# A change to a kernel

A Trainium2 kernel in Tile for eight cores. Each change is traced through the code before it is run; then its result is given, and at the end why.

## The inputs

From the reference program:

~~~python
kernel_name = 'mk_early_fusion_d1_tok_img1024_r4_e52a6f'
~~~

The reference program's inputs, by name, type and shape, before any split over the cores:

~~~text
x: bfloat16 [32, 3, 64, 64]
txt: bfloat16 [32, 128, 256]
L0_tok_W: bfloat16 [256, 768]
L0_tok_b: bfloat16 [256]
L0_tok_pos_emb: bfloat16 [16, 256]
L0_attn_time_decay: bfloat16 [256]
L0_attn_time_first: bfloat16 [256]
L0_attn_time_mix: bfloat16 [256]
L0_attn_Wk: bfloat16 [256, 256]
L0_attn_Wv: bfloat16 [256, 256]
L0_attn_Wr: bfloat16 [256, 256]
L0_attn_Wo: bfloat16 [256, 256]
L0_ffn_w_gate: bfloat16 [768, 256]
L0_ffn_w_up: bfloat16 [768, 256]
L0_ffn_w_down: bfloat16 [256, 768]
~~~

## The kernel

This version passes the check below.

~~~python
from concourse import mybir
from concourse.dve_ops import TENSOR_TENSOR_REDUCE_ADD_MAX, TENSOR_TENSOR_REDUCE_MULT_MAX
from concourse.libnrt import CoreAddress, get_dma_mask_from_physical, logical_to_physical_core_id
F32 = mybir.dt.float32
BF16 = mybir.dt.bfloat16
I16 = mybir.dt.int16
U16 = mybir.dt.uint16
I32 = mybir.dt.int32
ACT = mybir.ActivationFunctionType
ALU = mybir.AluOpType
AX = mybir.AxisListType
ENG = mybir.EngineType
ALL = ("core_a", "core_b", "hbm")
GROUPS = [list(range(8))]
QMAX = 32767.0
FLOOR = QMAX * 1e-12
NP = [128, 128, 128, 128, 64]
CHIP = 8
ARMS = 256
def input_shard_spec():
    return {
        "x": (ALL, None, None, None),
        "txt": (ALL, None, None),
        "L0_ffn_w_gate": (ALL, None),
        "L0_ffn_w_up": (ALL, None),
        "L0_ffn_w_down": (ALL, None),
    }
def kernel(tc, ins, outs):
    with tc.sbuf_pool(name="sb", bufs=1) as sb, tc.psum_pool(name="ps", bufs=1) as ps:
        with tc.manual_schedule(engines={ENG.PE, ENG.Activation, ENG.DVE, ENG.Pool, ENG.SP}):
            body(tc, ins, outs[0], sb, ps)
def body(tc, ins, out, sb, ps):
    nc = tc.nc
    V, S, G, T = nc.vector, nc.scalar, nc.gpsimd, nc.tensor
    x, txt = ins["x"], ins["txt"]
    def pair_f(n, bank):
        return ps.tile([128, 2, 512], F32, name=n, offset=bank * 2048)
    def bank_f(n, bank):
        return ps.tile([128, 512], F32, name=n, offset=bank * 2048)
    def bank_bf(n, bank):
        return ps.tile([128, 1024], BF16, name=n, offset=bank * 2048)
    wev = sb.tile([128, 8, 576], BF16, name="wev")
    evx = sb.tile([1, 8, 1], F32, name="evx")
    evf = sb.tile([1, 8, 4], F32, name="evf")
    fev = [sb.tile([128 if i < 4 else 64, 8, 256], BF16, name=f"fev{i}") for i in range(5)]
    txt_sb = sb.tile([128, 4, 256], BF16, name="txt_sb")
    x_sb = sb.tile([48, 1024], BF16, name="x_sb")
    wt_sb = sb.tile([128, 2, 768], BF16, name="wt_sb")
    pos_sb = sb.tile([16, 256], BF16, name="pos_sb")
    bias_sb = sb.tile([1, 256], BF16, name="bias_sb")
    par_sb = sb.tile([6, 128], BF16, name="par_sb")
    wa_sb = sb.tile([128, 4, 2, 256], BF16, name="wa_sb")
    wf_sb = sb.tile([128, 768], BF16, name="wf_sb")
    def load(dst, src):
        nc.sync.dma_start(out=dst, in_=src)
    def load_wa(i, n):
        load(wa_sb[:, i], ins[n][:, :].rearrange("(a p) c -> p a c", p=128))
    id_b = sb.tile([128, 128], BF16, name="id_b")
    G.memset(id_b[:], 0.0)
    G.affine_select(
        out=id_b[:], in_=id_b[:], compare_op=ALU.not_equal, fill=1.0, base=0,
        pattern=[[-1, 128]], channel_multiplier=1,
    )
    load(txt_sb[:], txt[:, :, :].rearrange("b p d -> p b d"))
    load(x_sb[:], x[:, :, :, :].rearrange("b c (y r) w -> (b c y) (r w)", r=16))
    load(wt_sb[:], ins["L0_tok_W"][:, :].rearrange("(a p) f -> p a f", p=128))
    for i, n in ((2, "L0_attn_time_mix"), (0, "L0_attn_time_decay"), (1, "L0_attn_time_first")):
        G.dma_start(out=par_sb[2 * i : 2 * i + 2, :], in_=ins[n][:].rearrange("(o p) -> o p", p=128))
    load_wa(0, "L0_attn_Wk")
    load(pos_sb[:], ins["L0_tok_pos_emb"][:, :])
    load(bias_sb[:], ins["L0_tok_b"][:].rearrange("(o d) -> o d", o=1))
    load_wa(1, "L0_attn_Wv")
    load_wa(2, "L0_attn_Wr")
    load(wf_sb[0:96, 0:256], ins["L0_ffn_w_gate"][:, :])
    load(wf_sb[0:96, 256:512], ins["L0_ffn_w_up"][:, :])
    load(wf_sb[96:128, :], ins["L0_ffn_w_down"][:, :])
    load_wa(3, "L0_attn_Wo")
    S.preload_act_table_set("natural_log_exp_and_others")
    def const(shape, dt, val, nm):
        t = sb.tile(shape, dt, name=nm)
        V.memset(t[:], val)
        return t
    ones_q = const([1, 128], F32, 1.0 / QMAX, "ones_q")
    ones_b = const([1, 64], BF16, 1.0, "ones_b")
    wz = const([128, 512], BF16, 0.0, "wz")
    def warm(nm, bank, n, rhs, lhs=None):
        pj = bank_f(f"warm_{nm}", bank)
        for _ in range(n):
            T.matmul(pj[:, 0 : rhs.shape[-1]], (wz if lhs is None else lhs)[:, 0:128], rhs, start=True, stop=True)
    warm("a", 7, 9, wz[:])
    epsk = const([128, 1], F32, 1e-16, "epsk")
    c60 = const([128, 1], F32, 60.0, "c60")
    c40 = const([128, 1], F32, 40.0, "c40")
    eps_sb = const([128, 1], F32, 1e-5, "eps_sb")
    xT = sb.tile([128, 2, 4, 145], BF16, name="xT")
    yk = sb.tile([128, 2, 4, 145], F32, name="yk")
    ykv = sb.tile([128, 2, 4, 145], F32, name="ykv")
    xn = sb.tile([128, 5, 256], F32, name="xn")
    xmx = const([128, 6], F32, 0.0, "xmx")
    V.memset(xmx[:, 5:6], FLOOR)
    for t in (xT, yk, ykv):
        V.memset(t[:, :, :, 0:1], 0.0)
    V.memset(wf_sb[0:96, 512:768], 0.0)
    id_f = sb.tile([128, 128], F32, name="id_f")
    G.tensor_copy(id_f[:], id_b[:])
    sel = sb.tile([16, 4, 16], BF16, name="sel")
    G.tensor_copy(sel[:], id_b[0:16, 0:16].unsqueeze(1).to_broadcast([16, 4, 16]))
    dec = sb.tile([128, 2, 4, 145], F32, name="dec")
    G.memset(dec[:], 1.0)
    G.memset(dec[:, :, :, 0:1], 0.0)
    class LN:
        def __init__(self, nm):
            self.mv = sb.tile([128, 5, 2], F32, name=f"mv_{nm}")
            self.st = sb.tile([128, 5, 6], F32, name=f"st_{nm}")
            self.rs = sb.tile([128, 5], F32, name=f"rs_{nm}")
            self.nb = sb.tile([128, 5], F32, name=f"nb_{nm}")
        def stats(self, i, ap):
            V.bn_stats(self.st[0 : NP[i], i, :], ap)
        def aggr(self, i):
            V.bn_aggr(self.mv[0 : NP[i], i, :], self.st[0 : NP[i], i, :])
        def rstd(self, a, b):
            n = NP[a]
            S.activation(self.rs[0:n, a:b], self.mv[0:n, a:b, 1], ACT.Ln, bias=eps_sb[0:n])
            S.activation(self.rs[0:n, a:b], self.rs[0:n, a:b], ACT.Exp, scale=-0.5)
        def nbias(self, a, b):
            n = NP[a]
            V.scalar_tensor_tensor(self.nb[0:n, a:b], self.mv[0:n, a:b, 0], -1.0, self.rs[0:n, a:b], ALU.mult, ALU.mult)
        def apply(self, eng, i, dst, ap):
            n = NP[i]
            if eng is S:
                S.activation(dst, ap, ACT.Identity, scale=self.rs[0:n, i : i + 1], bias=self.nb[0:n, i : i + 1])
            else:
                eng.tensor_scalar(dst, ap, self.rs[0:n, i : i + 1], self.nb[0:n, i : i + 1], ALU.mult, ALU.add)
    c7 = 1.0 / 7.0
    M = 12582912.0
    wmax = sb.tile([128, 24], F32, name="wmax")
    ws = sb.tile([128, 24], F32, name="ws")
    we = sb.tile([128, 24], F32, name="we")
    wd = sb.tile([128, 24], F32, name="wd")
    wr = sb.tile([128, 24], F32, name="wr")
    wq = sb.tile([128, 768], F32, name="wq")
    wqb = sb.tile([128, 768], BF16, name="wqb")
    def blk(t):
        return t[:].rearrange("p (n k) -> p n k", k=32)
    def bcol(t):
        return t[:].unsqueeze(2).to_broadcast([128, 24, 32])
    def dequant():
        V.tensor_reduce(wmax[:], blk(wf_sb), AX.X, ALU.max, apply_absolute_value=True)
        yield
        V.tensor_scalar_mul(ws[:], wmax[:], c7)
        yield
        for last in range(2):
            V.scalar_tensor_tensor(we[:], ws[:], 8.0, wmax[:], ALU.mult, ALU.subtract)
            yield
            V.tensor_tensor(we[:], ws[:], we[:], ALU.subtract)
            yield
            if not last:
                V.scalar_tensor_tensor(ws[:], we[:], c7, ws[:], ALU.mult, ALU.add)
                yield
        V.scalar_tensor_tensor(wd[:], wmax[:], -0.5714285714 * 2.0**-24, we[:], ALU.mult, ALU.is_gt)
        V.tensor_scalar_max(ws[:], ws[:], 1e-12)
        yield
        V.tensor_scalar(wd[:], wd[:], -(2.0**-15), 1.0, ALU.mult, ALU.add)
        V.reciprocal(wr[:], ws[:])
        yield
        V.tensor_tensor(wr[:], wr[:], wd[:], ALU.mult)
        yield
        V.tensor_tensor(blk(wq), blk(wf_sb), bcol(wr), ALU.mult)
        yield
        V.tensor_scalar(wq[:], wq[:], 192.0, M - 192.0, ALU.add, ALU.add)
        yield
        G.tensor_scalar(wq[:], wq[:], -M, 1.0, ALU.add, ALU.mult)
        yield
        G.tensor_tensor(blk(wqb), blk(wq), bcol(ws), ALU.mult)
    deq = dequant()
    ln1 = LN("a")
    xh = sb.tile([128, 5, 256], BF16, name="xh")
    for b in range(4):
        ln1.stats(b, txt_sb[:, b, :])
        if b:
            ln1.aggr(b - 1)
    xr = sb.tile([48, 4, 256], BF16, name="xr")
    V.tensor_copy(
        xr[:].rearrange("p n (y q) -> p n y q", q=16), x_sb[:].rearrange("p (y n q) -> p n y q", n=4, q=16)
    )
    ln1.aggr(3)
    ln1.rstd(0, 4)
    pxp = bank_bf("pxp", 6)
    for h in range(2):
        for nx in range(4):
            q = (h * 4 + nx) * 48
            T.transpose(pxp[:, q : q + 48], xr[:, nx, h * 128 : h * 128 + 128], id_b[0:48, 0:48])
    ptw = [bank_bf(f"ptw{h}", h) for h in range(2)]
    for half in range(2):
        for k in range(3):
            f = half * 3 + k
            for a in range(2):
                T.transpose(ptw[half][:, k * 256 + a * 128 : k * 256 + a * 128 + 128], wt_sb[:, a, f * 128 : f * 128 + 128], id_b[:])
    pp = bank_bf("pp", 5)
    T.transpose(pp[:, 0:6], par_sb[:], id_b[0:6, 0:6])
    def pta_transposes(c):
        pt = bank_bf(f"pta{c}", 2 + c)
        for i in range(3):
            for a in range(2):
                T.transpose(pt[:, i * 256 + a * 128 : i * 256 + a * 128 + 128], wa_sb[:, i, a, c * 128 : c * 128 + 128], id_b[:])
        return pt[:, 0:768].rearrange("p (i o) -> p i o", i=3)
    pT = sb.tile([128, 6, 64], BF16, name="pT")
    for c in range(3):
        for h in range(2):
            V.tensor_copy(
                pT[:, 2 * c + h, :].rearrange("p (b y n) -> p b y n", b=4, y=4),
                pxp[:, h * 192 : h * 192 + 192].rearrange("p (n b c y) -> p c b y n", n=4, b=4, c=3)[:, c],
            )
        if c == 0:
            ln1.nbias(0, 4)
    wtT = sb.tile([128, 6, 256], BF16, name="wtT")
    S.copy(wtT[:, 0:3, :], ptw[0][:, 0:768].rearrange("p (k o) -> p k o", k=3))
    V.tensor_copy(wtT[:, 3:6, :], ptw[1][:, 0:768].rearrange("p (k o) -> p k o", k=3))
    ln1.apply(S, 0, xh[:, 0, :], txt_sb[:, 0, :])
    for b in (1, 2, 3):
        ln1.apply(G, b, xh[:, b, :], txt_sb[:, b, :])
    par = sb.tile([128, 6], F32, name="par")
    V.tensor_copy(par[:], pp[:, 0:6])
    next(deq)
    tm = par[:, 4:6]
    tm1 = sb.tile([128, 2], F32, name="tm1")
    V.tensor_scalar(tm1[:], tm, -1.0, 1.0, ALU.mult, ALU.add)
    wm = sb.tile([128, 2, 2, 3, 256], BF16, name="wm")
    def img_matmul(dst, stop):
        for f in range(6):
            T.matmul(dst, pT[:, f], wtT[:, f, :], start=(f == 0), stop=False)
        T.matmul(dst, sel[:].rearrange("p b n -> p (b n)"), pos_sb[:], start=False, stop=False)
        T.matmul(dst, ones_b[:], bias_sb[:], start=False, stop=stop)
    pta0 = pta_transposes(0)
    ph_img = bank_f("ph_img", 4)[0:64, 0:256]
    img_matmul(ph_img, True)
    pta1 = pta_transposes(1)
    S.activation(wm[:, 0, 0], pta0, ACT.Copy, scale=tm[:, 0:1])
    dec2 = sb.tile([128, 2], F32, name="dec2")
    fw = sb.tile([128, 2], F32, name="fw")
    S.activation(dec2[:], par[:, 0:2], ACT.Exp)
    S.activation(fw[:], par[:, 2:4], ACT.Exp)
    S.activation(dec2[:], dec2[:], ACT.Exp, scale=-1.0)
    for o in range(2):
        G.tensor_scalar(dec[:, o], dec[:, o], dec2[:, o : o + 1], 1.0, ALU.mult, ALU.mult)
    pxt = [bank_bf(f"pxt{o}", 6 + o) for o in range(2)]
    for b in (0, 1, 2, 3):
        for o in range(2):
            T.transpose(pxt[o][:, b * 144 + 16 : b * 144 + 144], xh[:, b, o * 128 : o * 128 + 128], id_b[:])
    warm("b", 5, 4, wz[:])
    ln1.stats(4, ph_img)
    next(deq)
    ln1.aggr(4)
    ln1.rstd(4, 5)
    for _ in range(4):
        next(deq)
    ln1.nbias(4, 5)
    V.tensor_scalar_mul(wm[:, 0, 1], pta0, tm1[:, 0:1])
    V.tensor_scalar_mul(wm[:, 1, 0], pta1, tm[:, 1:2])
    ln1.apply(S, 4, xh[0:64, 4, :], ph_img)
    for o in range(2):
        T.transpose(
            pxt[o][:, 0:576].rearrange("p (b t) -> p b t", b=4)[:, :, 0:16],
            xh[0:64, 4, o * 128 : o * 128 + 128], id_b[0:64, 0:64],
        )
    for o in range(2):
        (V.tensor_copy if o else S.copy)(xT[:, o, :, 1:145], pxt[o][:, 0:576].rearrange("p (b t) -> p b t", b=4))
    V.tensor_scalar_mul(wm[:, 1, 1], pta1, tm1[:, 1:2])
    for _ in range(6):
        next(deq)
    gsb = sb.tile([128, 6, 576], F32, name="gsb")
    usb = sb.tile([128, 6, 576], F32, name="usb")
    def part(t, k):
        return t[:, 2 * k : 2 * k + 2, :].rearrange("p o (b t) -> p o b t", b=4)
    zk, den, er = part(gsb, 0), part(gsb, 1), part(gsb, 2)
    num, man, ex = part(usb, 0), part(usb, 1), part(usb, 2)
    sk = sb.tile([128, 2, 4, 145], F32, name="sk")
    skv = sb.tile([128, 2, 4, 145], F32, name="skv")
    rw = sb.tile([128, 2, 4, 144], BF16, name="rw")
    rwi = sb.tile([128, 2, 4, 16], BF16, name="rwi")
    def fl(ap):
        return ap.rearrange("p b t -> p (b t)")
    def bt(pt):
        return pt[:, :, 0:288].rearrange("p a (c t) -> p a c t", c=2)
    def b4(ap):
        return ap.rearrange("p (a c) t -> p a c t", a=2)
    def kvr(nm, i, o, bank):
        pt = pair_f(f"{nm}{o}", bank)
        for hf in range(2):
            for c in range(2):
                for s in range(2):
                    T.matmul(
                        pt[:, hf, 0:288], wm[:, c, s, i, o * 128 : o * 128 + 128],
                        xT[:, c, 2 * hf : 2 * hf + 2, 1 - s : 145 - s], start=(c == 0 and s == 0), stop=(c == 1 and s == 1),
                    )
        return pt
    def y_(o):
        return yk[:, o, :, 1:145]
    def yv_(o):
        return ykv[:, o, :, 1:145]
    def scan(dst, src, o):
        V.tensor_tensor_scan(fl(dst[:, o]), fl(dec[:, o]), fl(src[:, o]), 0.0, ALU.mult, ALU.add)
    def clip(dst, pt, sgn, cl):
        S.activation(b4(dst), bt(pt), ACT.Relu, scale=-sgn, bias=cl[:])
    def clip_exp(dst, src, cl):
        S.activation(dst, src, ACT.Exp, scale=-1.0, bias=cl[:])
    def den_scale(o):
        S.activation(den[:, o], y_(o), ACT.Identity, scale=fw[:, o : o + 1], bias=epsk[:])
    def den_add(o):
        G.tensor_tensor(den[:, o], den[:, o], sk[:, o, :, 0:144], ALU.add)
    def split_bits(o):
        di, mi, ei = den[:, o].bitcast(I32), man[:, o].bitcast(I32), ex[:, o].bitcast(I32)
        V.tensor_scalar(mi, di, 0x007FFFFF, 0x3F800000, ALU.bitwise_and, ALU.bitwise_or)
        V.tensor_scalar(ei, di, 0x7F800000, 0x7F800000, ALU.bitwise_and, ALU.bitwise_xor)
    def sig_den(o):
        V.scalar_tensor_tensor(man[:, o], er[:, o], 1.0, man[:, o], ALU.add, ALU.mult)
        S.activation(man[:, o], man[:, o], ACT.Ln)
        S.activation(man[:, o], man[:, o], ACT.Exp, scale=-1.0)
    pk0 = kvr("pk", 0, 0, 0)
    pk1 = kvr("pk", 0, 1, 2)
    pv0 = kvr("pv", 1, 0, 4)
    next(deq)
    clip(zk[:, 0], pk0, 1.0, c60)
    clip_exp(y_(0), zk[:, 0], c60)
    scan(sk, yk, 0)
    clip(zk[:, 1], pk1, 1.0, c60)
    den_scale(0)
    V.tensor_tensor(b4(yv_(0)), b4(y_(0)), bt(pv0), ALU.mult)
    clip_exp(y_(1), zk[:, 1], c60)
    scan(sk, yk, 1)
    den_add(0)
    pr0 = kvr("pr", 2, 0, 6)
    pv1 = kvr("pv", 1, 1, 0)
    pr1 = kvr("pr", 2, 1, 2)
    clip(zk[:, 0], pr0, -1.0, c40)
    den_scale(1)
    clip_exp(er[:, 0], zk[:, 0], c40)
    clip(zk[:, 1], pr1, -1.0, c40)
    den_add(1)
    next(deq, None)
    woT = sb.tile([128, 2, 256], BF16, name="woT")
    pto = bank_bf("pto", 4)
    for c in range(2):
        for a in range(2):
            T.transpose(pto[:, c * 256 + a * 128 : c * 256 + a * 128 + 128], wa_sb[:, 3, a, c * 128 : c * 128 + 128], id_b[:])
    pw = bank_bf("pw", 5)
    for h in range(2):
        T.transpose(pw[:, h * 96 : h * 96 + 96], wqb[0:96, h * 128 : h * 128 + 128], id_b[0:96, 0:96])
        T.transpose(pw[:, 192 + h * 96 : 288 + h * 96], wqb[0:96, 256 + h * 128 : 384 + h * 128], id_b[0:96, 0:96])
    for c in range(6):
        T.transpose(pw[:, 384 + c * 32 : 416 + c * 32], wqb[96:128, c * 128 : c * 128 + 128], id_b[96:128, 96:128])
    wmine = sb.tile([128, 576], BF16, name="wmine")
    split_bits(0)
    sig_den(0)
    clip_exp(er[:, 1], zk[:, 1], c40)
    S.activation(num[:, 0], yv_(0), ACT.Copy, scale=fw[:, 0:1])
    S.activation(woT[:], pto[:, 0:512].rearrange("p (c o) -> p c o", c=2), ACT.Copy, scale=0.5)
    scan(skv, ykv, 0)
    V.tensor_tensor(b4(yv_(1)), b4(y_(1)), bt(pv1), ALU.mult)
    split_bits(1)
    sig_den(1)
    S.copy(wmine[:], pw[:, 0:576])
    scan(skv, ykv, 1)
    G.tensor_tensor(man[:, 0], man[:, 0], ex[:, 0], ALU.mult)
    G.tensor_tensor(num[:, 0], num[:, 0], skv[:, 0, :, 0:144], ALU.add)
    G.tensor_tensor(rw[:, 0], num[:, 0], man[:, 0], ALU.mult)
    G.tensor_copy(rwi[:, 0], rw[:, 0, :, 0:16])
    V.scalar_tensor_tensor(num[:, 1], yv_(1), fw[:, 1:2], skv[:, 1, :, 0:144], ALU.mult, ALU.add)
    V.tensor_tensor(man[:, 1], man[:, 1], ex[:, 1], ALU.mult)
    V.tensor_tensor(rw[:, 1], num[:, 1], man[:, 1], ALU.mult)
    V.tensor_copy(rwi[:, 1], rw[:, 1, :, 0:16])
    with tc.collective(
        replica_groups=GROUPS, shared_outs=[wev[:], evx[:], evf[:]] + [f[:, 1:8, :] for f in fev], sems=10
    ) as cc:
        def bcast(k, dst, src, pat):
            inc = cc.remote_dma_broadcast_einops(dst, src, remote_sem=cc.sems[k], repeat=pat)
            cc.wait_inc(cc.sems[k], inc, acquire=[dst])
        bcast(0, wev[:], wmine[:], "R p f -> S p R f")
        wgu = sb.tile([128, 2, 2, 768], BF16, name="wgu")
        for t in range(2):
            for h in range(2):
                G.tensor_copy(
                    wgu[:, t, h, :].rearrange("p (r i) -> p r i", r=8),
                    wev[:, :, t * 192 + h * 96 : t * 192 + h * 96 + 96],
                )
        ln2 = LN("b")
        hm = sb.tile([128, 5, 256], F32, name="hm")
        hp = [bank_f(f"ph{i}", (2, 3, 6, 7, 1)[i])[0 : NP[i], 0:256] for i in range(5)]
        V.memset(ln2.mv[:], 1.0)
        def wo_half(i, o):
            lhs = rw[:, o, i, 16:144] if i < 4 else rwi[:, o].rearrange("p b n -> p (b n)")
            T.matmul(hp[i], lhs, woT[:, o, :], start=False, stop=(o == 1))
        for i in range(4):
            T.matmul(hp[i], id_b[:], txt_sb[:, i, :], start=True, stop=False)
        img_matmul(hp[4], False)
        warm("c", 0, 3, wz[:])
        for i in range(5):
            wo_half(i, 0)
        for i in range(5):
            wo_half(i, 1)
        warm("n0", 0, 4, wz[:])
        gate = sb.tile([128, 128], BF16, name="gate")
        def ln2_apply(a, b):
            ln2.rstd(a, b)
        def ln2_max(a, b):
            for j in range(a, b):
                V.tensor_reduce(xmx[0 : NP[j], j : j + 1], xn[0 : NP[j], j, :], AX.X, ALU.max, apply_absolute_value=True)
        ln2.stats(0, hp[0])
        ln2.stats(1, hp[1])
        ln2.aggr(0)
        ln2.aggr(1)
        ln2_apply(0, 2)
        ln2.stats(2, hp[2])
        ln2.stats(3, hp[3])
        ln2.nbias(0, 2)
        ln2.stats(4, hp[4])
        for i in (2, 3, 4):
            ln2.aggr(i)
        V.memset(gate[:], 0.0)
        warm("n1", 0, 8, wz[:], gate)
        ln2.apply(S, 0, xn[:, 0, :], hp[0])
        ln2_apply(2, 5)
        ln2.apply(S, 1, xn[:, 1, :], hp[1])
        ln2_max(0, 1)
        ln2.nbias(2, 5)
        ln2.apply(S, 2, xn[:, 2, :], hp[2])
        ln2.apply(S, 4, xn[0:64, 4, :], hp[4])
        ln2.apply(V, 3, xn[:, 3, :], hp[3])
        ln2_max(1, 2)
        ln2_max(3, 4)
        ln2_max(2, 3)
        ln2_max(4, 5)
        xmax = sb.tile([128, 1], F32, name="xmax")
        V.tensor_reduce(xmax[:], xmx[:], AX.X, ALU.max)
        def chip_max(loc, k, nm, slot, ev, banks, between=None):
            pm = bank_f(f"cm_{nm}", banks[0])
            T.transpose(pm[0:k, 0:128], loc, id_f[:])
            mine = sb.tile([k, 1], F32, name=f"mine_{nm}")
            V.tensor_reduce(mine[:], pm[0:k, 0:128], AX.X, ALU.max)
            bcast(slot, ev[:], mine[:], "R p f -> S f R p")
            if between is not None:
                between()
            pq = bank_f(f"cq_{nm}", banks[1])
            T.matmul(pq[:, 0 : 8 * k], ones_q[:], ev[:].rearrange("o r k -> o (r k)"), start=True, stop=True)
            red = sb.tile([128, k], F32, name=f"red_{nm}")
            V.tensor_reduce(red[:], pq[:, 0 : 8 * k].rearrange("p (r k) -> p k r", r=8), AX.X, ALU.max)
            return red
        dum = sb.tile([128, 1], F32, name="dum")
        S.activation(dum[:], xmx[:, 4:5], ACT.Sigmoid)
        for i in range(5):
            S.copy(hm[0 : NP[i], i, :], hp[i])
        sx = chip_max(xmax[:], 1, "x", 1, evx, (5, 5), lambda: warm("x0", 0, 5, wz[:]))
        ix = sb.tile([128, 1], F32, name="ix")
        V.reciprocal(ix[:], sx[:])
        xi = sb.tile([128, 5, 256], I16, name="xi")
        xb = sb.tile([128, 5, 256], BF16, name="xb")
        pxt2 = [bank_bf(f"pxt2{o}", 4 + o) for o in range(2)]
        x2 = sb.tile([128, 2, 576], BF16, name="x2")
        for i, eng in ((0, V), (2, S), (1, G), (3, V), (4, S)):
            n = NP[i]
            if eng is S:
                S.activation(xi[0:n, i], xn[0:n, i], ACT.Copy, scale=ix[0:n])
            else:
                eng.tensor_scalar(xi[0:n, i], xn[0:n, i], ix[0:n], 1.0, ALU.mult, ALU.mult)
        warm("x1", 0, 4, wz[:])
        for i in range(5):
            n = NP[i]
            V.tensor_copy(xb[0:n, i], xi[0:n, i])
            for o in range(2):
                T.transpose(pxt2[o][:, i * 128 : i * 128 + n], xb[0:n, i, o * 128 : o * 128 + 128], id_b[0:n, 0:n])
            if i in (0, 4):
                warm(f"x2{i}", 0, 1 if i == 0 else 3, wz[:, 0:256])
        for hf in (slice(0, 288), slice(288, 576)):
            S.copy(x2[:, 0, hf], pxt2[0][:, hf])
            V.tensor_copy(x2[:, 1, hf], pxt2[1][:, hf])
        def gu_matmul(pt, t, c):
            for hf in range(2):
                for h in range(2):
                    T.matmul(
                        pt[:, hf, 0:288], wgu[:, t, h, c * 128 : c * 128 + 128],
                        x2[:, h, hf * 288 : hf * 288 + 288], start=(h == 0), stop=(h == 1),
                    )
        ga = sb.tile([128, 6, 576], F32, name="ga")
        ua = sb.tile([128, 6, 576], F32, name="ua")
        sga = sb.tile([128, 3, 576], F32, name="sga")
        dm = [
            t[:].rearrange("p o b t -> p (o b t)")[:, j * 576 : j * 576 + 576] for t in (sk, skv) for j in range(2)
        ]
        mx = sb.tile([128, 4, 7], F32, name="mx")
        ix2 = sb.tile([128, 1], F32, name="ix2")
        sx2 = sb.tile([128, 1], F32, name="sx2")
        G.tensor_tensor(ix2[:], ix[:], ix[:], ALU.mult)
        G.tensor_tensor(sx2[:], sx[:], sx[:], ALU.mult)
        def a2(ap):
            return ap.rearrange("p (a t) -> p a t", a=2)
        def mulmax(out_, a, b, m):
            V.tensor_tensor_reduce(out=out_, in0=a, in1=b, scale=1.0, scalar=0.0, op0=ALU.mult, op1=ALU.max, accum_out=m)
        def absmax_g(c):
            V.tensor_reduce(mx[:, 0, c : c + 1], ga[:, c], AX.X, ALU.max)
        def absmax_u(c):
            V.tensor_reduce(
                mx[:, 1, c : c + 1], pus[c][:, :, 0:288], AX.XY, ALU.max, apply_absolute_value=True
            )
        def pair_sub(q, c, j):
            t = (ga, ua)[q]
            G.tensor_tensor(dm[j], t[:, c - 1], t[:, c], ALU.subtract)
        def pair_relu(j):
            S.activation(dm[j], dm[j], ACT.Relu)
        def pair_max(q, c, j):
            V.tensor_tensor_reduce(
                out=dm[j], in0=dm[j], in1=(ga, ua)[q][:, c], scale=1.0, scalar=0.0, op0=ALU.add, op1=ALU.max,
                accum_out=mx[:, q, c : c + 1],
            )
        V.memset(mx[:, :, 0:6], 0.0)
        V.memset(mx[:, :, 6:7], FLOOR)
        G.tensor_scalar(mx[:, 0:3, 6], mx[:, 0:3, 6], ix[:], 1.0, ALU.mult, ALU.mult)
        G.tensor_scalar(mx[:, 3, 6:7], mx[:, 3, 6:7], ix2[:], 1.0, ALU.mult, ALU.mult)
        pus = {}
        def copy_u(c, eng=S):
            (S.copy if eng is S else eng.tensor_copy)(a2(usb[:, c]), pus[c][:, :, 0:288])
        pgc, sgc = {}, {}
        def ps_dummies(pt, n):
            for _ in range(n):
                T.matmul(pt[:, 1, 288:512], wz[:, 0:128], wz[:, 0:224], start=True, stop=True)
        for c in range(6):
            pgc[c], pus[c] = pair_f(f"pg{c}", 4 * (c % 2)), pair_f(f"pu{c}", 4 * (c % 2) + 2)
            gu_matmul(pgc[c], 0, c)
            if c == 5:
                ps_dummies(pgc[c], 6)
            gu_matmul(pus[c], 1, c)
        def act_g(c):
            S.activation(a2(ga[:, c]), pgc[c][:, :, 0:288], ACT.Abs)
        def act_s(c):
            S.activation(a2(sga[:, c % 3]), pgc[c][:, :, 0:288], ACT.Sigmoid, scale=sx[:])
        def act_u(c):
            S.activation(a2(ua[:, c]), pus[c][:, :, 0:288], ACT.Abs)
        def max_s(c):
            mulmax(sga[:, c % 3], sga[:, c % 3], ga[:, c], mx[:, 2, c : c + 1])
        def max_u(c):
            mulmax(sga[:, c % 3], sga[:, c % 3], ua[:, c], mx[:, 3, c : c + 1])
        for c in range(3):
            act_g(c)
            if c == 0:
                absmax_u(0)
            act_s(c)
            if c == 1:
                absmax_g(0)
                absmax_u(1)
            act_u(c)
        max_s(0)
        absmax_g(1)
        max_u(0)
        max_s(1)
        max_s(2)
        max_u(1)
        act_g(3)
        pair_sub(0, 3, 0)
        act_s(3)
        act_u(3)
        pair_sub(1, 3, 1)
        max_s(3)
        max_u(2)
        act_g(4)
        pair_relu(0)
        act_g(5)
        pair_sub(0, 5, 2)
        pair_max(0, 3, 0)
        max_u(3)
        act_s(4)
        max_s(4)
        pair_relu(1)
        pair_max(1, 3, 1)
        act_u(4)
        max_u(4)
        act_u(5)
        pair_sub(1, 5, 3)
        act_s(5)
        max_s(5)
        pair_relu(2)
        pair_max(0, 5, 2)
        max_u(5)
        pair_relu(3)
        pair_max(1, 5, 3)
        copy_u(4)
        mxl = sb.tile([128, 4], F32, name="mxl")
        V.tensor_reduce(mxl[:], mx[:], AX.X, ALU.max)
        def again(c, bank, eng=S):
            pus[c] = pair_f(f"pu{c}b", bank)
            gu_matmul(pus[c], 1, c)
            if eng is S:
                copy_u(c)
        copy_u(5)
        warm("u", 0, 5, wz[:])
        again(3, 4, V)
        warm("w", 0, 5, wz[:])
        again(0, 2)
        order = (4, 0, 1, 2, 3)
        def gate_tile(k):
            i = order[k]
            n = NP[i]
            pt = pair_f(f"pq{i}", (4, 6, 2)[k % 3])
            for c in range(6):
                for h in range(2):
                    T.matmul(
                        pt[:, c // 4, (c % 4) * 128 : (c % 4) * 128 + n], wgu[:, 0, h, c * 128 : c * 128 + 128],
                        x2[:, h, i * 128 : i * 128 + n], start=(h == 0), stop=(h == 1),
                    )
            return pt[:].rearrange("p a f -> p (a f)").rearrange("p (c t) -> p c t", t=128)[:, 0:6, 0:n]
        pgs = {}
        def first_tiles():
            copy_u(3, V)
            again(1, 6)
            again(2, 2)
        gm = chip_max(mxl[:], 4, "f", 2, evf, (0, 1), first_tiles)
        pgs[0] = gate_tile(0)
        pgs[1] = gate_tile(1)
        pgs[2] = gate_tile(2)
        isc = sb.tile([128, 4], F32, name="isc")
        sc0 = sb.tile([128, 1], F32, name="sc0")
        sc3 = sb.tile([128, 1], F32, name="sc3")
        mm4 = sb.tile([128, 4], F32, name="mm4")
        V.reciprocal(isc[:], gm[:])
        V.tensor_scalar_mul(sc0[:], gm[:, 0:1], sx[:])
        V.scalar_tensor_tensor(mm4[:, 2:3], gm[:, 0:1], 1.0 / 65536.0, isc[:, 2:3], ALU.mult, ALU.mult)
        V.scalar_tensor_tensor(mm4[:, 3:4], gm[:, 2:3], gm[:, 1:2], isc[:, 3:4], ALU.mult, ALU.mult)
        V.tensor_scalar_mul(sc3[:], gm[:, 3:4], sx2[:])
        gq = sb.tile([128, 6, 576], I16, name="gq")
        uq = sb.tile([128, 6, 576], I16, name="uq")
        sq = sb.tile([128, 6, 576], U16, name="sq")
        ob = sb.tile([128, 6, 576], BF16, name="ob")
        sg = gsb
        fin = [fev[i][:, 0, :] for i in range(5)]
        ov = out[:, :, :].rearrange("(r b) t d -> b t r d", b=4)
        def sl(i):
            return slice(i * 128, i * 128 + NP[i])
        def quant_g(k):
            s = sl(order[k])
            if k == 1:
                V.tensor_scalar_mul(gq[:, :, s], pgs[k], isc[:, 0:1])
            else:
                S.activation(gq[:, :, s], pgs[k], ACT.Copy, scale=isc[:, 0:1])
            S.activation(sg[:, :, s], gq[:, :, s], ACT.Sigmoid, scale=sc0[:])
        def quant_u(k):
            s = sl(order[k])
            G.tensor_scalar(uq[:, :, s], usb[:, :, s], isc[:, 1:2], 1.0, ALU.mult, ALU.mult)
        def quant_s(i):
            s = sl(i)
            if i == order[0]:
                V.tensor_scalar(sq[:, :, s], sg[:, :, s], 65536.0, 1.0, ALU.mult, ALU.mult)
            else:
                G.tensor_scalar(sq[:, :, s], sg[:, :, s], 65536.0, 1.0, ALU.mult, ALU.mult)
        def mul_s(i):
            s = sl(i)
            V.scalar_tensor_tensor(gq[:, :, s], gq[:, :, s], mm4[:, 2:3], sq[:, :, s], ALU.mult, ALU.mult)
        parts = [(i, 0, NP[i]) for i in order[:4]] + [(order[4], 0, 64), (order[4], 64, 128)]
        def ps_(k):
            i, a, b = parts[k]
            return slice(i * 128 + a, i * 128 + b)
        def mul_u(k):
            s = ps_(k)
            V.scalar_tensor_tensor(gq[:, :, s], gq[:, :, s], mm4[:, 3:4], uq[:, :, s], ALU.mult, ALU.mult)
        def to_b(k):
            s = ps_(k)
            (G if k in (1, 2) else V).tensor_copy(ob[:, :, s], gq[:, :, s])
        pds = {}
        did = sb.tile([128, 128], F32, name="did")
        def resid(k):
            i, a, b = parts[k]
            pds[k] = bank_f(f"pd{k}", (0, 1, 0, 1, 2, 3)[k])
            n = NP[i]
            T.matmul(pds[k][0:b, 0:256], did[0:n, 0:b], hm[0:n, i, :], start=True, stop=False)
        def down(k):
            i, a, b = parts[k]
            for c in range(6):
                T.matmul(
                    pds[k][0:b, 0:256], ob[:, c, i * 128 : i * 128 + b], wev[:, :, 384 + c * 32 : 416 + c * 32],
                    start=False, stop=(c == 5),
                )
        def finish(k):
            i, a, b = parts[k]
            S.activation(fin[i][a:b], pds[k][a:b, 0:256], ACT.Copy, scale=sc3[a:b])
        def send(k):
            i, a, b = parts[k]
            for arm in tc.SwitchCoreId([ENG.Pool, ENG.SP], n=ARMS):
                me, rank = int(arm) % 128, arm.logical % CHIP
                first = arm.logical - rank
                phys = [logical_to_physical_core_id(first + q, arm.node_id_4) for q in range(CHIP)]
                to = CoreAddress.from_physical(phys[0])
                if rank:
                    mask = get_dma_mask_from_physical(me, phys[0])
                    cc.remote_dma(
                        fev[i][a:b, rank, :], fin[i][a:b], remote_sem=cc.sems[3 + k], local_sem=cc.sems[9],
                        pid=to.pnc, routing_id=to.rid, dma_engine_mask=mask,
                    )
                    if k == 5:
                        cc.wait_inc(cc.sems[9], 6 * mask.bit_count(), acquire_for_writing=fin, block_collective=True)
                else:
                    due = sum(get_dma_mask_from_physical(p, phys[0]).bit_count() for p in phys[1:])
                    cc.wait_inc(cc.sems[3 + k], due, acquire=[fev[i][a:b, 1:8, :]])
                    if i < 4:
                        load(ov[i, 16 + a : 16 + b], fev[i][a:b])
                    else:
                        for q in range(4):
                            load(ov[q, 0:16], fev[i][16 * q : 16 * q + 16])
        quant_u(0)
        quant_g(0)
        quant_g(1)
        G.tensor_scalar(did[:], id_f[:], isc[:, 3:4], ix2[:], ALU.mult, ALU.mult)
        quant_u(1)
        quant_s(order[0])
        quant_u(2)
        quant_g(2)
        quant_s(order[1])
        mul_s(order[0])
        mul_u(0)
        to_b(0)
        pgs[3] = gate_tile(3)
        resid(0)
        resid(1)
        down(0)
        mul_s(order[1])
        quant_u(3)
        quant_g(3)
        quant_s(order[2])
        mul_u(1)
        finish(0)
        pgs[4] = gate_tile(4)
        quant_u(4)
        to_b(1)
        send(0)
        resid(4)
        resid(5)
        down(1)
        mul_s(order[2])
        quant_g(4)
        quant_s(order[3])
        mul_u(2)
        to_b(2)
        finish(1)
        resid(2)
        down(2)
        mul_s(order[3])
        quant_s(order[4])
        send(1)
        finish(2)
        send(2)
        mul_u(3)
        to_b(3)
        resid(3)
        warm("d3", 6, 3, wz[:])
        down(3)
        warm("d4", 6, 2, wz[:])
        mul_s(order[4])
        finish(3)
        send(3)
        for k in (4, 5):
            mul_u(k)
            to_b(k)
            down(k)
            finish(k)
            send(k)
~~~

## The check

Each version is built for the chip and then run in the instruction-level simulator with its race detector on. The run must end, and the outputs must be finite and agree with the reference within bounds. A version can fail by a data race, a semaphore race, a deadlock, NaN or inf, wrong values, a read of memory that it has not written, or a refusal by the build. The simulator fills memory that was never written with NaN and refuses most reads of bytes that still belong to an earlier tile. Tile gives a tile its slot at its first write; tiles of one tag take their slots in the order in which the code first writes them, while other ready work may be reordered; a deadlock over slots is found when the kernel is built. The race detector takes semaphore waits and drains, with what follows from them, as order. Queue order serves between TensorE's matmuls and transposes, except in the row-tile case below; on another engine it does not order a compute instruction's write after an earlier compute instruction's read, whatever the distance. It also counts as data races, when nothing orders them, two engines on one PSUM bank and 32-partition quadrant, reads included; two matmuls from different row tiles of one tiling mode into one bank and quadrant; and two Pool instructions in which different Q7 cores both read or both write the same 16 partitions, the cores being counted from each operand's start partition. A wait on an engine's compute instruction covers its earlier compute instructions. Most reads of SBUF or PSUM bytes last written under another tensor's name are refused, padding included.

## Change 1, to the kernel above

~~~diff
--- before.py
+++ after.py
@@ -649,19 +649,33 @@
                 V.tensor_scalar(sq[:, :, s], sg[:, :, s], 65536.0, 1.0, ALU.mult, ALU.mult)
             else:
                 G.tensor_scalar(sq[:, :, s], sg[:, :, s], 65536.0, 1.0, ALU.mult, ALU.mult)
+        def dve_c(i):
+            return slice(0, 5 if i == order[4] else 6)
+        def pool_mul(i):
+            s = sl(i)
+            t = [dm[j][:, 0:128] for j in range(3)]
+            G.tensor_scalar(t[2], uq[:, 5, s], mm4[:, 3:4], 1.0, ALU.mult, ALU.mult)
+            G.tensor_copy(t[1], gq[:, 5, s])
+            G.tensor_scalar(t[0], sq[:, 5, s], mm4[:, 2:3], 1.0, ALU.mult, ALU.mult)
+            G.tensor_tensor(t[0], t[0], t[1], ALU.mult)
+            G.tensor_scalar(t[0], t[0], M, -M, ALU.add, ALU.add)
+            G.tensor_tensor(t[0], t[0], t[2], ALU.mult)
+            G.tensor_scalar(ob[:, 5, s], t[0], M, -M, ALU.add, ALU.add)
         def mul_s(i):
-            s = sl(i)
-            V.scalar_tensor_tensor(gq[:, :, s], gq[:, :, s], mm4[:, 2:3], sq[:, :, s], ALU.mult, ALU.mult)
+            s, c = sl(i), dve_c(i)
+            V.scalar_tensor_tensor(gq[:, c, s], gq[:, c, s], mm4[:, 2:3], sq[:, c, s], ALU.mult, ALU.mult)
         parts = [(i, 0, NP[i]) for i in order[:4]] + [(order[4], 0, 64), (order[4], 64, 128)]
         def ps_(k):
             i, a, b = parts[k]
             return slice(i * 128 + a, i * 128 + b)
         def mul_u(k):
             s = ps_(k)
-            V.scalar_tensor_tensor(gq[:, :, s], gq[:, :, s], mm4[:, 3:4], uq[:, :, s], ALU.mult, ALU.mult)
+            c = dve_c(parts[k][0])
+            V.scalar_tensor_tensor(gq[:, c, s], gq[:, c, s], mm4[:, 3:4], uq[:, c, s], ALU.mult, ALU.mult)
         def to_b(k):
             s = ps_(k)
-            (G if k in (1, 2) else V).tensor_copy(ob[:, :, s], gq[:, :, s])
+            c = dve_c(parts[k][0])
+            (G if k in (1, 2) else V).tensor_copy(ob[:, c, s], gq[:, c, s])
         pds = {}
         did = sb.tile([128, 128], F32, name="did")
         def resid(k):
@@ -742,12 +756,13 @@
         mul_s(order[3])
         quant_s(order[4])
         send(1)
+        pool_mul(order[4])
         finish(2)
         send(2)
         mul_u(3)
         to_b(3)
         resid(3)
-        warm("d3", 6, 3, wz[:])
+        warm("d3", 6, 1, wz[:])
         down(3)
         warm("d4", 6, 2, wz[:])
         mul_s(order[4])
~~~

### Trace

1. The diff by hunk.
 - `dve_c(i)` is new. It gives channels 0:5 for `order[4]` and 0:6 otherwise.
 - `pool_mul(i)` is new. It holds seven Pool instructions on `dm[0..2][:, 0:128]` (bytes of `sk` and `skv`), `uq`, `gq`, `sq`, `mm4` and `ob[:, 5, s]`.
 - `mul_s`, `mul_u` and `to_b` take the channel slice `c` in place of `:`.
 - The call `pool_mul(order[4])` is placed after `send(1)` and before `finish(2)`.
 - `warm("d3", 6, 3, wz[:])` becomes one matmul on PSUM bank 6.
 - No semaphore, pool tag or tile is added.

2. Channel coverage. `order = (4, 0, 1, 2, 3)`, so `order[4]` is 3 and `sl(3)` is 384:512.
 - First trip, `mul_s(4)`: `dve_c(4)` is 0:6 over 512:576, as before.
 - Middle trip, `mul_u(2)`: `parts[2]` is (1, 0, 128), channels 0:6 over 128:256, as before.
 - Last trips, k=4 and k=5: `parts` give (3, 0, 64) and (3, 64, 128), channels 0:5 over 384:448 and 448:512.
 - `down(4)` reads `ob[:, c, 384:448]` and `down(5)` reads `ob[:, c, 384:512]`, for c from 0 to 5.
 - Is channel 5 ever left unwritten? `G.tensor_scalar(ob[:, 5, s], ...)` with s = 384:512 writes all 128 columns before either `down` is issued in the code. All six channels are covered.

3. Inputs of `pool_mul(3)`.
 - `uq[:, 5, 384:512]` comes from `quant_u(4)`, which writes `uq[:, :, s]` with s = `sl(order[4])`.
 - `gq[:, 5, 384:512]` comes from the ScalarE branch of `quant_g(4)`, all six channels.
 - `sq[:, 5, 384:512]` comes from `quant_s(order[4])`, whose Pool branch also covers six channels. It stands directly before `send(1)`.
 - `mm4` columns 2 and 3 are written by two VectorE instructions right after `gm`.
 - Could VectorE overwrite `gq[:, 5, s]` first? `mul_s(3)` now covers 0:5 only. The four earlier `mul_s` calls use other columns. Pool therefore reads the quantised gate value, which is what the first multiplication needs.

4. Scratch bytes. `dm` is built from `sk` and `skv`: `dm[0]` is elements 0:576 of `sk`, `dm[1]` is 576:1152 of `sk`, and `dm[2]` is 0:576 of `skv`. Each row holds 2·4·145 = 1160 elements, so all the slices fit.
 - The three scratch pieces `[:, 0:128]` do not overlap.
 - Does an earlier access still hold them? The last users are `pair_relu` and `pair_max` for j = 0 to 3. They come before the reduction into `mxl`, whose value passes through `chip_max` into `gm` and then `mm4`.
 - The first write, to `t[2]`, reads `mm4`, so it already follows those accesses; the write to `t[1]` touches bytes last used by `pair_max(1, 3, 1)`, ahead of the same reduction. The tile framework also tracks these accesses by tile.
 - Is the name foreign? The views carry the names `sk` and `skv`, and every element is written by `pool_mul` before it is read. No stale name is read.

5. Pool against Pool. The seven instructions chain through `t[0]`, `t[1]` and `t[2]`, partly in place.
 - The Trainium skill says that consecutive Pool instructions do not order different Q7 cores when one reads partitions that another core wrote. Every operand here starts at partition 0 and spans 128, so core k uses partitions 16k to 16k+15 in each instruction. No core crosses into another's share.
 - Read-after-write and write-after-read on `t[0]` are dependencies between tracked tile accesses, so the framework emits what waits they need. The kernel writes none by hand even for its existing chains, such as `man`, `num` and `rw` on Pool.

6. VectorE and Pool together. While Pool reads `gq[:, 5, 384:512]`, elements 3264 to 3391 of the row, VectorE may run `mul_s(3)`. That spans at most 384 to 4·576+511 = 2815.
 - `mul_u(3)` with i=2 reaches at most 5·576+383 = 3263, just below.
 - In `ob`, `to_b(4)` and `to_b(5)` write up to element 2815, and `to_b(3)` up to 3263. Pool writes 3264 to 3391.
 - These do not overlap even when each pattern is taken as one interval. Contention for the shared SBUF port costs only time.

7. Operand legality. All operands of the added instructions lie in SBUF, so the rule that GpSimd cannot touch PSUM is kept.
 - Types are int16 and uint16 in, fp32 in the middle, bf16 out, with fp32 `[128, 1]` pointer scalars. Existing Pool lines already convert to and from int16, take pointer scalars and write bf16.
 - Nothing accumulates, so no low-precision accumulation check applies.

8. Values. The old path computes `(gq*mm4[2])*sq`, stores int16, then `(gq*mm4[3])*uq`, stores int16, then copies to bf16. The new path computes `(sq*mm4[2])*gq`, adds and subtracts M = 12582912 = 1.5·2^23, multiplies by `uq*mm4[3]`, and repeats the rounding.
 - Does adding M round to an integer for both signs? The values stay near ±32767, far inside 2^22, where fp32 spacing around M is 1. So yes.
 - The product order differs by a few fp32 roundings and can flip an occasional near-tie by one count out of 32767. Even an unrounded intermediate would differ by half a count, and bf16 output is far coarser. `mm4` already carries the maxima, so int16 saturation was not doing work that is now lost.

9. Waiting cycles. On rank 0, `send(1)` contains `cc.wait_inc(cc.sems[3 + k], due, ...)`. If Pool takes part, `pool_mul` follows the arrival of the seven peers' data.
 - Can those peers wait on rank 0? Their `send(1)` needs their own `finish(1)`, hence `down(1)` and `to_b(1)`, all ahead of `pool_mul`. The printed late sends go only to rank 0, and no peer waits for data from it there.
 - On other ranks `finish(2)` needs `to_b(2)`, issued on Pool before `send(1)`. `down(4)` waits for `pool_mul`, which waits only on earlier work. No cycle closes.

10. The shortened warm-up. `warm_d3` writes bank 6 with `start=True, stop=True` and nobody reads the result. `quant_g(4)` is the reader of the pair at banks 6 and 7, and the first `warm_d3` matmul still takes that dependency. Two fewer matmuls remove no wait that any other access uses, and `warm("d4", 6, 2, ...)` remains a TensorE write to the same bank in program order.

11. Weighing. The riskiest new access is Pool's read of `gq[:, 5, 384:512]` beside VectorE's in-place `mul_s(3)`. It is closed by `slice(0, 5 if i == order[4] else 6)`. The replaced arithmetic is equivalent up to rare rounding ties. No fault emerged, so the forecast is that the version passes, with some doubt left for rounding of the Pool arithmetic and builder checks that are not printed.

Verdict before the run: it passes the check (chance of passing: 88 in 100).

### Result

The version passed the check.

## Why change 1 passed

A near version was refused by the build:

~~~text
ValueError: Not enough space for pool "sb" with 208.78125 kb per partition, max_allocated=0 in MemoryType.SB. There was 207.8740234375 kb per partition left
Pool allocated at kernel.py:37
~~~

From that version to this one:

~~~diff
--- before.py
+++ after.py
@@ -654,12 +654,12 @@
         def pool_mul(i):
             s = sl(i)
-            t = [sb.tile([128, 128], F32, name=f"pmul{j}") for j in range(3)]
-            G.tensor_scalar(t[2][:], uq[:, 5, s], mm4[:, 3:4], 1.0, ALU.mult, ALU.mult)
-            G.tensor_copy(t[1][:], gq[:, 5, s])
-            G.tensor_scalar(t[0][:], sq[:, 5, s], mm4[:, 2:3], 1.0, ALU.mult, ALU.mult)
-            G.tensor_tensor(t[0][:], t[0][:], t[1][:], ALU.mult)
-            G.tensor_scalar(t[0][:], t[0][:], M, -M, ALU.add, ALU.add)
-            G.tensor_tensor(t[0][:], t[0][:], t[2][:], ALU.mult)
-            G.tensor_scalar(ob[:, 5, s], t[0][:], M, -M, ALU.add, ALU.add)
+            t = [dm[j][:, 0:128] for j in range(3)]
+            G.tensor_scalar(t[2], uq[:, 5, s], mm4[:, 3:4], 1.0, ALU.mult, ALU.mult)
+            G.tensor_copy(t[1], gq[:, 5, s])
+            G.tensor_scalar(t[0], sq[:, 5, s], mm4[:, 2:3], 1.0, ALU.mult, ALU.mult)
+            G.tensor_tensor(t[0], t[0], t[1], ALU.mult)
+            G.tensor_scalar(t[0], t[0], M, -M, ALU.add, ALU.add)
+            G.tensor_tensor(t[0], t[0], t[2], ALU.mult)
+            G.tensor_scalar(ob[:, 5, s], t[0], M, -M, ALU.add, ALU.add)
         def mul_s(i):
             s, c = sl(i), dve_c(i)
@@ -763,5 +763,5 @@
         to_b(3)
         resid(3)
-        warm("d3", 6, 3, wz[:])
+        warm("d3", 6, 1, wz[:])
         down(3)
         warm("d4", 6, 2, wz[:])
~~~

The change could most easily have broken on SBUF space, and `t = [dm[j][:, 0:128] for j in range(3)]` keeps it right. It allocates nothing, because `dm` is a set of views of `sk` and `skv`.

The near version instead wrote `sb.tile([128, 128], F32, name=f"pmul{j}")` three times: 128 × 4 = 512 bytes each, 1536 bytes or 1.5 KiB per partition. Its message asks for 208.78125 KiB with 207.8740234375 left, which is 929 bytes too much. Without the three tiles the request is 207.28125 KiB, leaving 607 bytes. The limit comes from the message; the subtraction ties it to those tiles, since the other differing lines only index them or change a matmul count.

Borrowing is safe in this code. The last earlier users of the borrowed bytes, the `pair_max` calls, precede `V.tensor_reduce(mxl[:], mx[:], AX.X, ALU.max)`. Its result reaches `mm4` through `gm`, and the first scratch write reads `mm4[:, 3:4]`. Each scratch piece is written before it is read.

The split between engines also holds: `slice(0, 5 if i == order[4] else 6)` keeps VectorE off channel 5 of tile 3, while Pool writes `ob[:, 5, s]` for `down` to read.

On a chip. No chip run of this version is shown, and a pass in the simulator leaves that open.

The trace in hindsight. Step 4 decided it, with the "No semaphore, pool tag or tile is added" of step 1: the scratch is borrowed and its earlier users are finished. The trace did not name space as a risk, and the near run shows that it was one.

Step 9 is false in "`pool_mul` follows the arrival of the seven peers' data": that `cc.wait_inc` only declares a count, and the dependent `load` is issued by `nc.sync`, so the arrival does not hold Pool. Its finding of no cycle stands.

The result settles, for this check's simulator, the doubts over Pool rounding and builder checks. Step 5's waits rest on the framework, since none are printed.

To carry over. When a change to a nearly full SBUF pool needs scratch, add up any new tile in bytes against the space left. If it borrows dead bytes instead, find the dependency that puts their last users before the first new write.
